# A change to a kernel

A Trainium2 kernel in raw Bass. Each change is traced through the code before it is run; then its result is given, and at the end why.

## The inputs

From the reference program:

~~~python
kernel_name = 'mk_xattn_ffn_d4_seqx_r8_31d0da'
~~~

The reference program's inputs, by name, type and shape:

~~~text
x: float32 [128, 64, 128]
ctx_768: float32 [128, 64, 96]
L0_xattn_Wq: float32 [128, 1024]
L0_xattn_Wk: float32 [96, 1024]
L0_xattn_Wv: float32 [96, 1024]
L0_xattn_Wo: float32 [1024, 128]
L0_xattn_bo: float32 [128]
L0_ffn_shared_w1: float32 [256, 128]
L0_ffn_shared_w2: float32 [128, 256]
L0_ffn_expert_w1: float32 [8, 256, 128]
L0_ffn_expert_w2: float32 [8, 128, 256]
L0_ffn_router_w: float32 [8, 128]
L0_ffn_ln_gamma: float32 [128]
L0_ffn_ln_beta: float32 [128]
L1_xattn_Wq: float32 [128, 128]
L1_xattn_bq: float32 [128]
L1_xattn_Wk: float32 [96, 128]
L1_xattn_bk: float32 [128]
L1_xattn_Wv: float32 [96, 128]
L1_xattn_bv: float32 [128]
L1_xattn_Wo: float32 [128, 128]
L1_xattn_bo: float32 [128]
L1_ffn_w1: float32 [128, 512]
L1_ffn_b1: float32 [512]
L1_ffn_w2: float32 [512, 128]
L1_ffn_b2: float32 [128]
L2_xattn_Wq: float32 [128, 1024]
L2_xattn_Wk: float32 [96, 1024]
L2_xattn_Wv: float32 [96, 1024]
L2_xattn_Wo: float32 [1024, 128]
L2_xattn_bo: float32 [128]
L2_ffn_m1: float32 [128, 64]
L2_ffn_m2: float32 [64, 8, 64]
L2_ffn_mb: float32 [8, 64]
L2_ffn_w1: float32 [128, 8, 64]
L2_ffn_w2: float32 [64, 8, 128]
L2_ffn_b2: float32 [128]
L3_xattn_w_q: float32 [128, 1024]
L3_xattn_w_k: float32 [96, 1024]
L3_xattn_w_v: float32 [96, 1024]
L3_xattn_w_out: float32 [1024, 128]
L3_xattn_b_out: float32 [128]
L3_ffn_gate_w: float32 [8, 128]
L3_ffn_experts_gate_up: float32 [8, 352, 128]
L3_ffn_experts_down: float32 [8, 128, 176]
L3_ffn_shared_gate_w: float32 [352, 128]
L3_ffn_shared_up_w: float32 [352, 128]
L3_ffn_shared_down_w: float32 [128, 352]
L3_ffn_shared_expert_gate_w: float32 [1, 128]
~~~

## The kernel

This version passes the check below. Parts that the changes do not touch are left out, as marked.

~~~python
from contextlib import ExitStack
import numpy as np
import concourse.bass as bass
from concourse import mybir
F32 = mybir.dt.float32
F32R = mybir.dt.float32r
ALU = mybir.AluOpType
ACT = mybir.ActivationFunctionType
AX = mybir.AxisListType
P = 128
D = 128
CTX = 96
# ... lines 13 to 16 left out
GT = G * P
EPS = 1e-5
class Core:
    def __init__(self, nc, ctx, dram):
# ... lines 21 to 28 left out
        self.xT = [sb(f"xT{s}", [P, GT]) for s in range(2)]
# ... lines 30 to 34 left out
        self.ident = sb("ident", [P, P])
# ... lines 36 to 38 left out
        self.psum = ctx.enter_context(nc.psum_tensor("bank", [P, 8, 512], F32))
        self.bank = [self.psum[:, i, :] for i in range(8)]
        self.ahead = Ahead(self, ctx)
class Ahead:
# ... lines 43 to 75 left out
    def quantise(self, dve):
# ... lines 77 to 89 left out
        for m, rows in ((0, 18), (1, 9)):
# ... lines 91 to 94 left out
            bc = (lambda rows, width: lambda a: a.unsqueeze(2).to_broadcast([P, rows, width]))(rows, width)
# ... lines 96 to 139 left out
def transpose_group(nc, pe, c, bank, j, xh_ready, xt_done):
    pe.wait_ge(xh_ready, j + 1)
    for t in range(G):
        last = nc.tensor.transpose(bank[:, t * P:(t + 1) * P], c.xh[:, t, :], c.ident[:, :])
    last.then_inc(xt_done, 1)
def keep_transposed(nc, act, c, bank, j, slot, xt_done, xT_ready, affine=None):
    act.wait_ge(xt_done, j + 1)
    if affine is None:
        nc.scalar.activation(c.xT[slot][:, :], bank[:, :], ACT.Copy).then_inc(xT_ready, 1)
    else:
        nc.scalar.activation(c.xT[slot][:, :], bank[:, :], ACT.Identity, scale=affine[:, 0:1], bias=affine[:, 1:2])\
            .then_inc(xT_ready, 1)
def split_transposed(nc, dve, c, j, slot, xT_ready, xT_split):
    dve.wait_ge(xT_ready, j + 1)
    nc.vector.tensor_copy(c.xT_hi[slot][:, :], c.xT[slot][:, :]).then_inc(xT_split, 1)
    dve.wait_ge(xT_split, 2 * j + 1)
    nc.vector.tensor_tensor(c.xT_lo[slot][:, :], c.xT[slot][:, :], c.xT_hi[slot][:, :].bitcast(F32), ALU.subtract)\
# ... lines 157 to 178 left out
def load_stream(c):
    nc = c.nc
    with ExitStack() as st:
# ... lines 182 to 185 left out
        with nc.Block() as block:
            @block.sync
            def _(sp):
# ... lines 189 to 191 left out
                sp.dma_start(c.ident[:, :], c.dram["ident"]).then_inc(ident_in, 16)
# ... lines 193 to 253 left out
def split_context(nc, pool, c, ct, ct_hi, ct_lo, j, slot, turn, ct_in, ct_split):
    pool.wait_ge(ct_in[slot], 16 * (turn + 1))
    nc.gpsimd.tensor_tensor(ct_hi[slot][:, :], ct[slot][:, :], c.one[0:CTX, :].to_broadcast([CTX, GT]), ALU.mult)\
        .then_inc(ct_split, 1)
    pool.wait_ge(ct_split, 2 * j + 1)
    nc.gpsimd.tensor_tensor(ct_lo[slot][:, :], ct[slot][:, :], ct_hi[slot][:, :].bitcast(F32), ALU.subtract)\
# ... lines 260 to 266 left out
def wide_attention(c, tag, heads, dh, scale):
    nc, dram = c.nc, c.dram
    K, Q, NS = CTX, heads // 4, NG * (heads // 4)
    paired = dh == SEQ
    rows = P if paired else K
    with ExitStack() as st:
# ... lines 273 to 286 left out
        ct_hi, ct_lo = ([sb(f"ct{n}{s}{tag}", [K, GT], F32R) for s in range(2)] for n in ("_hi", "_lo"))
# ... lines 288 to 302 left out
        max_ready, S_read, exp_done, total_ready, inv_ready, prob_ready = (
            sem(n) for n in ("max_ready", "S_read", "exp_done", "total_ready", "inv_ready", "prob_ready"))
# ... lines 305 to 314 left out
        def per_segment(a):
            return a.unsqueeze(2).to_broadcast([P, 16, SEQ])
        with nc.Block() as block:
# ... lines 318 to 330 left out
            def _(pool):
                for j in range(2):
                    split_context(nc, pool, c, ct, ct_hi, ct_lo, j, j, 0, ct_in, ct_split)
# ... lines 334 to 337 left out
                def group(i, slot, turn=None):
                    for k in range(Q):
                        if k or started(i, 1):
                            multiply(i * Q + k - 1, (slot * Q + k - 1) % 2)
                        if k == 1 and turn is not None:
                            split_context(nc, pool, c, ct, ct_hi, ct_lo, i + 1, 1 - slot, turn, ct_in, ct_split)
# ... lines 344 to 350 left out
            def _(pe):
# ... lines 352 to 370 left out
                def projection(m, i, slot, k, u, step):
                    x_parts = c.xT_hi[slot][:, :], c.xT_lo[slot][:, :]
                    ct_parts = ct_hi[slot][:, :], ct_lo[slot][:, :]
# ... lines 374 to 383 left out
                def value(m, slot, k, u, step):
                    tok = slice(u * P, (u + 1) * P)
                    weights = tuple(M[:, 4 * k:4 * k + 4, :].rearrange("p h d -> p (h d)") for M in (M_hi, M_lo))
                    product(nc, rot.bank(step, f"V{u}")[:, :], (ct_hi[slot][:, tok], ct_lo[slot][:, tok]), weights)\
                        .then_inc(V_done, 1)
                def transposed_probs(n, half, prob_slot, step):
                    if half == 0:
                        pe.wait_ge(prob_ready, n + 1)
                    for u in range(4):
                        cols = slice((4 * half + u) * P, (4 * half + u + 1) * P)
                        last = nc.tensor.transpose(rot.bank(step, f"T{half}")[:, u * P:(u + 1) * P],
                                                   prob[:, prob_slot, cols], c.ident[:, :])
# ... lines 396 to 487 left out
            def _(act):
# ... lines 489 to 521 left out
                def exponentials(n, prob_slot):
                    act.wait_ge(S_read, n + 2)
                    nc.scalar.activation(prob[:, prob_slot, :], prob[:, prob_slot, :], ACT.Exp).then_inc(exp_done, 1)
# ... lines 525 to 548 left out
            def _(dve):
# ... lines 550 to 584 left out
                def totals(n, prob_slot):
                    dve.wait_ge(exp_done, n + 1)
# ... lines 587 to 599 left out
                def finish(i):
                    xg = c.x[:, bass.ts(i, G), :]
                    dve.wait_ge(out_read, i + 2)
                    nc.vector.tensor_tensor(xg, xg, bo[:, :].unsqueeze(1).to_broadcast([P, G, D]), ALU.add)\
# ... lines 604 to 635 left out
def narrow_attention(c, tag, heads, dh, scale):
    nc, dram = c.nc, c.dram
    K, Q, R, W = CTX, 4, 4, dh + 1
    NS = NG * Q
    with ExitStack() as st:
# ... lines 641 to 643 left out
        wq_hi, wq_lo = sb("nwq_hi", [D, P], F32R), sb("nwq_lo", [D, P], F32R)
        wk_hi, wk_lo = sb("nwk_hi", [K, P], F32R), sb("nwk_lo", [K, P], F32R)
# ... lines 646 to 650 left out
        ct_hi, ct_lo = ([sb(f"nct{n}{s}", [K, GT], F32R) for s in range(2)] for n in ("_hi", "_lo"))
# ... lines 652 to 662 left out
        t_bank = c.bank[6:8]
# ... lines 664 to 670 left out
        max_ready, S_read, exp_done, inv_ready, out_ready = (
            sem(n) for n in ("max_ready", "S_read", "exp_done", "inv_ready", "out_ready"))
# ... lines 673 to 688 left out
        with nc.Block() as block:
# ... lines 690 to 697 left out
            def _(pool):
                nc.gpsimd.memset(values[:, :, :, :, :], 1.0).then_inc(ones_set, 1)
                split_context(nc, pool, c, ct, ct_hi, ct_lo, 0, 0, 0, ct_in, ct_split)
                def split_tokens(j, slot):
                    pool.wait_ge(xT_ready, j + 1)
                    nc.gpsimd.tensor_tensor(c.xT_hi[slot][:, :], c.xT[slot][:, :], c.one[:, :].to_broadcast([P, GT]),
                                            ALU.mult).then_inc(xT_split, 1)
                    pool.wait_ge(xT_split, 2 * j + 1)
                    nc.gpsimd.tensor_tensor(c.xT_lo[slot][:, :], c.xT[slot][:, :], c.xT_hi[slot][:, :].bitcast(F32),
                                            ALU.subtract).then_inc(xT_split, 1)
                def mask_queries(j, slot):
                    pool.wait_ge(q_kept, j + 1)
                    for k in range(Q):
                        nc.gpsimd.tensor_tensor(qm[:, slot, k, :], qT[:, :], band_mask[:, k:k + 1].to_broadcast([P, GT]),
                                                ALU.mult).then_inc(qm_ready, 1)
                def add_bias(j):
                    pool.wait_ge(sum_done, j + 1)
                    xg = c.x[:, bass.ts(j, G), :]
                    nc.gpsimd.tensor_tensor(xg, xg, bo_all[:, :].unsqueeze(1).to_broadcast([P, G, D]), ALU.add)\
                        .then_inc(x_done, 1)
                def group(i, slot, turn):
                    if turn is not None:
                        split_context(nc, pool, c, ct, ct_hi, ct_lo, i + 1, 1 - slot,
                                      turn, ct_in, ct_split)
                        split_tokens(i + 1, 1 - slot)
                    if started(i, 2):
                        add_bias(i - 2)
                    if turn is not None:
                        mask_queries(i + 1, 1 - slot)
                split_tokens(0, 0)
                pool.wait_ge(w_in, 16 * len(loads))
                mask_queries(0, 0)
                pool.wait_ge(bias_ready, 1)
                straight(group)
                add_bias(NG - 2)
                add_bias(NG - 1)
            @block.tensor
            def _(pe):
                def project_q(j, slot):
                    pe.wait_ge(xT_split, 2 * j + 2)
                    product(nc, t_bank[0][:, :], (wq_hi[:, :], wq_lo[:, :]), (c.xT_hi[slot][:, :], c.xT_lo[slot][:, :]))\
                        .then_inc(Q_done, 1)
                def project_k(j, slot, bank):
                    pe.wait_ge(ct_split, 2 * j + 2)
                    product(nc, bank[:, :], (wk_hi[:, :], wk_lo[:, :]), (ct_hi[slot][:, :], ct_lo[slot][:, :]))\
                        .then_inc(K_done, 1)
                def project_v(slot, bank):
                    for t in range(G):
                        last = nc.tensor.matmul(bank[:, t * P:(t + 1) * P], ct[slot][:, t * P:(t + 1) * P], wv[:, :],
                                                start=True, stop=True)
                    last.then_inc(V_done, 1)
                def turn_probs(n, half):
                    for u in range(4):
                        s = 4 * half + u
                        last = nc.tensor.transpose(t_bank[half][:, u * P:(u + 1) * P],
                                                   prob[:, n % 2, s * P:(s + 1) * P], c.ident[:, :])
                    last.then_inc(T_done, 1)
                def scores(k, slot):
                    for j in range(2):
                        for t in range(G):
                            for b in range(2):
                                tok = slice((2 * t + b) * SEQ, (2 * t + b + 1) * SEQ)
                                ctx = 4 * (t // 2) + 2 * b + t % 2
                                ctx = slice(ctx * SEQ, (ctx + 1) * SEQ)
                                for r in range(2):
                                    band = slice((2 * (k // 2) + r) * 32, (2 * (k // 2) + r + 1) * 32)
                                    col = (j * G + t) * SEQ
                                    last = nc.tensor.matmul(s_bank[k % 2][b * SEQ:(b + 1) * SEQ, r, col:col + SEQ],
                                                            qm[band, slot, 2 * (k % 2) + j, tok], kT[slot][band, ctx],
                                                            start=True, stop=True)
                    last.then_inc(S_done, 1)
                def output(k, slot):
                    for r in range(2):
                        for j in range(2):
                            for u in range(2):
                                for b in range(2):
                                    for t in range(2):
                                        head = head_of(k, r, j)
                                        col = (u * heads + head) * W
                                        last = nc.tensor.matmul(o_bank[b * SEQ:(b + 1) * SEQ, t, col:col + W],
                                                                probT[t * SEQ:(t + 1) * SEQ, 4 * r + 2 * j + u,
                                                                      b * SEQ:(b + 1) * SEQ],
                                                                values[t * SEQ:(t + 1) * SEQ, slot, 2 * u + b, head, :],
                                                                start=True, stop=True)
                    last.then_inc(O_done, 1)
                def turn_output(j):
                    pe.wait_ge(out_ready, j + 1)
                    for t in range(G):
                        last = nc.tensor.transpose(t_bank[1][:, t * P:(t + 1) * P],
                                                   out_n[:, t % 2, (t // 2) * P:(t // 2 + 1) * P], c.ident[:, :])
                    last.then_inc(OT_done, 1)
                def project_out(j):
                    pe.wait_ge(oT_kept, j + 1)
                    for t in range(G):
                        last = nc.tensor.matmul(t_bank[1][:, t * D:(t + 1) * D], oT[:, t * P:(t + 1) * P], wo[:, :],
                                                start=True, stop=True)
                    last.then_inc(Y_done, 1)
                def wait_for_t_banks(i, k, more):
                    m = i * Q + k
                    if more or k == 0:
                        pe.wait_ge((v_kept, xT_ready, k_kept, q_kept)[k], i + (1 if k == 0 else 2))
                    if not more or k == 1 or k == 2 or not started(i, 1):
                        if started(i, 1) or k > 2:
                            pe.wait_ge(T_kept, 2 * m - 4)
                    if k == 0 and started(i, 2):
# ... lines 803 to 811 stand in the diff
                        m = i * Q + k
                        older = k >= 2 or started(i, 1)
# ... lines 814 to 823 stand in the diff
                            pe.wait_ge(qm_ready, i * Q + 2 * k + 2)
                        if k == 0:
                            pe.wait_ge(k_kept, i + 1)
                        if older:
                            pe.wait_ge(S_read, m - 1)
                        scores(k, slot)
                        if older:
                            pe.wait_ge(T_kept, 2 * m - 2)
                        if k == 0 and more:
                            if not started(i, 1):
                                pe.wait_ge(q_kept, 1)
                            transpose_group(nc, pe, c, xt_bank, i + 1, xh_ready, xt_done)
                        if k == 1 and more:
                            if not started(i, 1):
                                pe.wait_ge(xT_ready, 2)
                            project_k(i + 1, 1 - slot, t_bank[0])
                        if k == 2 and more:
                            project_q(i + 1, 1 - slot)
                        if k == 3 and more:
                            project_v(1 - slot, t_bank[0])
                        if k == 2 and started(i, 1):
                            turn_output(i - 1)
                        if k == 3 and started(i, 1):
                            project_out(i - 1)
                        if older:
                            output((k - 2) % Q, slot if k >= 2 else 1 - slot)
                transpose_group(nc, pe, c, xt_bank, 0, xh_ready, xt_done)
                pe.wait_ge(w_in, 16 * len(loads))
                pe.wait_ge(ones_set, 1)
                nc.tensor.matmul(c.bank[4][:, 0:D], bv[:, :], wo[:, :], start=True, stop=True).then_inc(bias_done, 1)
                pe.wait_ge(w_split, 4)
                project_k(0, 0, t_bank[1])
                pe.wait_ge(xT_ready, 1)
                project_q(0, 0)
                pe.wait_ge(k_kept, 1)
                project_v(0, t_bank[1])
                pe.wait_ge(bias_ready, 1)
                straight(group)
                for n in (NS - 2, NS - 1):
                    pe.wait_ge(exp_done, n + 1)
                    pe.wait_ge(T_kept, 2 * n)
                    pe.wait_ge(sum_done, NG - 1)
                    turn_probs(n, 0)
                    turn_probs(n, 1)
                    pe.wait_ge(T_kept, 2 * n + 2)
                    output(n % Q, 1)
                turn_output(NG - 1)
                project_out(NG - 1)
            @block.scalar
            def _(act):
                scales.roots(act)
                act.wait_ge(scales.ready, 1)
                scale_group(nc, c, 0, xh_ready)
                keep_transposed(nc, act, c, xt_bank, 0, 0, xt_done, xT_ready)
                scale_group(nc, c, 1, xh_ready)
                act.wait_ge(w_in, 16 * len(loads))
                act.wait_ge(ones_set, 1)
                def keep_k(j, slot, bank):
                    act.wait_ge(K_done, j + 1)
                    nc.scalar.activation(kT[slot][:, :], bank[:, :], ACT.Identity, bias=bk[:, 0:1]).then_inc(k_kept, 1)
                def keep_q(j):
                    act.wait_ge(Q_done, j + 1)
                    if started(j, 1):
                        act.wait_ge(qm_ready, Q * j)
                    nc.scalar.activation(qT[:, :], t_bank[0][:, :], ACT.Identity, bias=bq[:, 0:1]).then_inc(q_kept, 1)
                def keep_v(j, slot, bank):
                    act.wait_ge(V_done, j + 1)
                    nc.scalar.activation(values[:, slot, :, :, 0:dh], bank[:, :].rearrange("p (t h d) -> p t h d", t=G, d=dh),
                                         ACT.Copy).then_inc(v_kept, 1)
                def keep_probs(n, half):
                    act.wait_ge(T_done, 2 * n + half + 1)
                    nc.scalar.activation(probT[:, 4 * half:4 * half + 4, :].rearrange("p s q -> p (s q)"),
                                         t_bank[half][:, :], ACT.Copy).then_inc(T_kept, 1)
                def exponentials(n, prob_slot):
                    act.wait_ge(S_read, n + 1)
                    nc.scalar.activation(prob[:, prob_slot, :], prob[:, prob_slot, :], ACT.Exp).then_inc(exp_done, 1)
                def keep_output(j):
                    act.wait_ge(OT_done, j + 1)
                    nc.scalar.activation(oT[:, :], t_bank[1][:, :], ACT.Copy).then_inc(oT_kept, 1)
                def group(i, slot, turn):
                    more = turn is not None
                    for k in range(Q):
# ... lines 906 to 917 left out
                        if k == 1 and more:
                            keep_k(i + 1, 1 - slot, t_bank[0])
                        if k == 3 and more:
                            keep_v(i + 1, 1 - slot, t_bank[0])
                        if k == 3 and ahead(i, 2):
                            scale_group(nc, c, i + 2, xh_ready)
                keep_k(0, 0, t_bank[1])
                keep_q(0)
                keep_v(0, 0, t_bank[1])
# ... lines 927 to 933 left out
            def _(dve):
                scales.compute(dve)
                dve.wait_ge(w_in, 16 * len(loads))
                for n, (w, hi, lo) in enumerate(((wq, wq_hi, wq_lo), (wk, wk_hi, wk_lo))):
# ... lines 938 to 943 left out
                def softmax(n, k):
# ... lines 945 to 950 left out
                    nc.vector.tensor_tensor(segments(prob[:, slot, :]), scores,
                                            neg_max[:, slot, :].unsqueeze(2).to_broadcast([P, 16, SEQ]), ALU.add)\
                        .then_inc(S_read, 1)
                def normalise_output(j):
                    dve.wait_ge(O_done, (j + 1) * Q)
                    o = o_bank[:, :, 0:2 * heads * W].rearrange("p t (g w) -> p t g w", w=W)
                    nc.vector.reciprocal(inv[:, :, :].unsqueeze(3), o[:, :, :, dh:W]).then_inc(inv_ready, 1)
                    dve.wait_ge(inv_ready, j + 1)
                    nc.vector.tensor_tensor(out_n[:, :, :].rearrange("p t (g d) -> p t g d", d=dh), o[:, :, :, 0:dh],
                                            inv[:, :, :].unsqueeze(3).to_broadcast([P, 2, 2 * heads, dh]), ALU.mult)\
                        .then_inc(out_ready, 1)
                def add_output(j):
                    dve.wait_ge(Y_done, j + 1)
                    xg = c.x[:, bass.ts(j, G), :]
                    nc.vector.tensor_tensor(xg, t_bank[1][:, :].rearrange("p (t d) -> p t d", t=G), xg, ALU.add)\
# ... lines 966 to 995 left out
class Experts:
# ... lines 997 to 1005 left out
    def run(self, load_weights, prepare_dve, complete_dve, prepare_pe, between_roots, prepare_act, route, weights, weights_at,
# ... lines 1007 to 1034 left out
        with nc.Block() as block:
# ... lines 1036 to 1050 left out
            def _(pe):
# ... lines 1052 to 1068 left out
                def group(i, slot, first):
                    pe.wait_ge(xT_split, 2 * i + 2)
                    for t in range(G):
                        last = nc.tensor.matmul(xr_bank[:, t * R:(t + 1) * R], c.xT[slot][:, t * P:(t + 1) * P],
# ... lines 1073 to 1124 left out
            def _(dve):
# ... lines 1126 to 1130 left out
                def add(i, slot, ex):
# ... lines 1132 to 1135 left out
                    nc.vector.tensor_tensor(out, y_bank[ex % NY][:, :].rearrange("p (t d) -> p t d", t=G),
                                            self.gates[:, slot, :, ex:ex + 1].to_broadcast([P, G, D]), ALU.mult)\
# ... lines 1138 to 1145 left out
                def group(i, slot, first):
# ... lines 1147 to 1152 left out
                    nc.vector.tensor_tensor(shifted[:, :, :], logits[:, :, 0:8],
                                            self.top[:, :].unsqueeze(2).to_broadcast([P, G, 8]), ALU.subtract)\
# ... lines 1155 to 1182 left out
def first_of_largest(nc, ch, values, order, largest, eq, key_max):
    def bc(a):
        return a[:, :].unsqueeze(2).to_broadcast([P, G, 8])
    return [
        lambda: ch.link(nc.vector.reduce_max(largest[:, :], values[:, :, 0:8], AX.X)),
        lambda: ch.link(nc.vector.tensor_tensor(eq[:, :, :], values[:, :, 0:8], bc(largest), ALU.is_equal)),
        lambda: ch.link(nc.vector.tensor_tensor(eq[:, :, :], eq[:, :, :],
                                                order[:, :].unsqueeze(1).to_broadcast([P, G, 8]), ALU.mult)),
# ... lines 1191 to 1193 left out
def softmax8(nc, ch, e, probs, total):
    return [
        lambda: ch.link(nc.vector.reduce_sum(total[:, :], e[:, :, 0:8], AX.X)),
        lambda: ch.link(nc.vector.reciprocal(total[:, :], total[:, :])),
        lambda: ch.link(nc.vector.tensor_tensor(probs[:, :, :], e[:, :, 0:8],
                                                total[:, :].unsqueeze(2).to_broadcast([P, G, 8]), ALU.mult)),
    ]
def ternary_moe(c):
# ... lines 1202 to 1204 left out
    with ExitStack() as st:
# ... lines 1206 to 1224 left out
        def prepare_pe(pe):
            c.ahead.quantised_all(pe)
            for m in range(2):
                for b, chunks in enumerate(batches):
# ... lines 1229 to 1231 left out
                    for u, n in enumerate(chunks):
                        last = nc.tensor.transpose(c.bank[k % 2][:, u * P:(u + 1) * P], c.ahead.quant[m][:, n, :],
                                                   c.ident[:, :])
# ... lines 1235 to 1246 left out
        def route(nc, ch, e, slot):
            return softmax8(nc, ch, e, probs, total) + first_of_largest(nc, ch, probs, order, largest, eq, key_max) + [
                lambda: ch.link(nc.vector.tensor_tensor(x.gates[:, slot, :, 1:9], eq[:, :, :],
                                                        largest[:, :].unsqueeze(2).to_broadcast([P, G, 8]), ALU.mult)),
# ... lines 1251 to 1253 left out
def gated_moe(c):
    nc, dram = c.nc, c.dram
    C, F, R, LAG, SLOTS = 14, 126, 9, 4, 5
    with ExitStack() as st:
# ... lines 1258 to 1277 left out
        gate_bank, up_bank, g_bank, yT_bank, bank = c.bank[0:2], c.bank[2:4], c.bank[4:6], c.bank[6], c.bank[7]
# ... lines 1279 to 1294 left out
        with nc.Block() as block:
# ... lines 1296 to 1305 left out
            def _(pool):
                nc.gpsimd.memset(gates[:, :, :], 0.0).then_inc(gates_zero, 1)
                pool.wait_ge(c.ahead.experts_in, 64)
                nc.gpsimd.tensor_tensor(owner[:, :, :].rearrange("p n f -> p (n f)"),
                                        c.ahead.owner.rearrange("p n f -> p (n f)"),
                                        c.one[0:CTX, :].to_broadcast([CTX, C * F]), ALU.mult).then_inc(owner_kept, 1)
                def split_hi(j, slot):
                    pool.wait_ge(xT_ready, j + 1)
                    nc.gpsimd.tensor_tensor(c.xT_hi[slot][:, :], c.xT[slot][:, :], c.one[:, :].to_broadcast([P, GT]), ALU.mult)\
                        .then_inc(xT_split, 1)
                def split_lo(j, slot):
                    pool.wait_ge(xT_split, 2 * j + 1)
                    nc.gpsimd.tensor_tensor(c.xT_lo[slot][:, :], c.xT[slot][:, :], c.xT_hi[slot][:, :].bitcast(F32),
# ... lines 1319 to 1337 left out
            def _(pe):
                def router(j, slot):
                    pe.wait_ge(xT_ready, j + 1)
                    for s in range(G):
                        last = nc.tensor.matmul(bank[:, s * R:(s + 1) * R], c.xT[slot][:, s * P:(s + 1) * P], WR[:, :],
                                                start=True, stop=True)
                    last.then_inc(router_done, 1)
                def turn_gates(j):
                    pe.wait_ge(chain, (j + 1) * 20)
                    for s in range(G):
                        last = nc.tensor.transpose(bank[0:CTX, s * P:(s + 1) * P], gates[:, s, :], c.ident[:, :])
# ... lines 1349 to 1384 left out
                def turn_output(i):
                    pe.wait_ge(yT_kept, i + 1)
                    for s in range(G):
                        last = nc.tensor.transpose(bank[:, s * P:(s + 1) * P], yT[:, s * P:(s + 1) * P], c.ident[:, :])
# ... lines 1389 to 1484 left out
            def _(dve):
# ... lines 1486 to 1491 left out
                def shift_logits(j):
# ... lines 1493 to 1498 left out
                    nc.vector.tensor_tensor(shifted[:, :, :], logits[:, :, 0:8],
                                            top[:, :].unsqueeze(2).to_broadcast([P, G, 8]), ALU.subtract)\
# ... lines 1501 to 1569 left out
def piecewise_ffn(c):
    nc, dram = c.nc, c.dram
    N, LAG = 4, 3
    with ExitStack() as st:
# ... lines 1574 to 1581 left out
        y, y_grid = sb("py", [P, G, D]), sb("py_grid", [P, G, D])
# ... lines 1583 to 1595 left out
        with nc.Block() as block:
# ... lines 1597 to 1611 left out
            def _(pe):
# ... lines 1613 to 1619 left out
                def hidden(i, n, slot):
# ... lines 1621 to 1623 left out
                    nc.tensor.matmul(h_bank[n % 2][:, :], w1[:, n * P:(n + 1) * P], c.xT[slot][:, :],
                                     start=True, stop=True).then_inc(H_done, 1)
                def interpolate(i, n):
# ... lines 1627 to 1629 left out
                    nc.tensor.matmul(y_bank[n % 2][:, :], c.ident[:, :], G0[:, n, :], start=True, stop=False)
# ... lines 1631 to 1661 left out
            def _(act):
# ... lines 1663 to 1667 left out
                nc.scalar.activation(four[:, :], c.ident[:, :], ACT.Copy, scale=4.0).then_inc(four_set, 1)
# ... lines 1669 to 1713 left out
            def _(dve):
# ... lines 1715 to 1735 left out
                def add_bias(i, slot):
# ... lines 1737 to 1739 left out
                    nc.vector.tensor_tensor(y[:, :, :], o_bank[slot][:, :].rearrange("p (t d) -> p t d", t=G),
                                            b2[:, :].unsqueeze(1).to_broadcast([P, G, D]), ALU.add).then_inc(out_read, 1)
# ... lines 1742 to 1769 left out
def masked_ffn(c):
    nc, dram = c.nc, c.dram
    DL, F, PARTS = 64, 512, 8
    with ExitStack() as st:
# ... lines 1774 to 1800 left out
        with nc.Block() as block:
# ... lines 1802 to 1821 left out
            def _(pe):
# ... lines 1823 to 1832 left out
                def low_rank(i, slot):
                    pe.wait_ge(xT_ready, i + 1)
                    nc.tensor.matmul(lr_bank[0:DL, :], m1[:, :], c.xT[slot][:, :], start=True, stop=True)\
# ... lines 1836 to 1842 left out
                def turn(i, t):
# ... lines 1844 to 1846 left out
                    for f in range(4):
                        last = nc.tensor.transpose(eqT_bank[:, f * P:(f + 1) * P], marks[:, f * P:(f + 1) * P], c.ident[:, :])
                    last.then_inc(turned, 1)
                def hidden(i, t, slot):
                    pe.wait_ge(relu_ready, i * G + t + 1)
                    for f in range(4):
                        last = nc.tensor.matmul(mid_bank[t % 2][:, f * P:(f + 1) * P], w1[:, f * P:(f + 1) * P],
                                                c.xT[slot][:, t * P:(t + 1) * P], start=True, stop=True)
# ... lines 1855 to 1930 left out
            def _(dve):
                scales.compute(dve)
                dve.wait_ge(w_in, 16 * len(loads))
                def per_part(a):
                    return a.unsqueeze(2).to_broadcast([P, PARTS, F // PARTS])
# ... lines 1936 to 1957 left out
                def finish(i):
                    dve.wait_ge(sum_done, i + 2)
                    xg = c.x[:, bass.ts(i, G), :]
                    nc.vector.tensor_tensor(xg, xg, b2[:, :].unsqueeze(1).to_broadcast([P, G, D]), ALU.add)\
# ... lines 1962 to 1997 left out
def build(nc, dram, only=None):
# ... lines 1999 to 2006 left out
        if only not in (None, "fL3"):
            store_stream(c)
def lay_out(inp):
    a = {k: np.asarray(v) for k, v in inp.items()}
    o = {
        "x": a["x"].reshape(NT, P, D).transpose(1, 0, 2),
        "ctxP": a["ctx_768"].reshape(NG * 2, 2, 2, SEQ, CTX).transpose(0, 2, 1, 3, 4).reshape(NT * P, CTX).T,
        "ident": np.eye(P, dtype=np.float32),
# ... lines 2015 to 2071 left out
~~~

## The check

Each version is built for the chip and then run in the instruction-level simulator with its race detector on. The run must end, and the outputs must be finite and agree with the reference within bounds. A version can fail by a data race, a semaphore race, a deadlock, NaN or inf, wrong values, a read of memory that it has not written, or a refusal by the build. The simulator fills memory that was never written with NaN and refuses most reads of bytes that still belong to an earlier tile. The race detector takes semaphore waits and drains, with what follows from them, as order. Queue order serves between TensorE's matmuls and transposes, except in the row-tile case below; on another engine it does not order a compute instruction's write after an earlier compute instruction's read, whatever the distance. It also counts as data races, when nothing orders them, two engines on one PSUM bank and 32-partition quadrant, reads included; two matmuls from different row tiles of one tiling mode into one bank and quadrant; and two Pool instructions in which different Q7 cores both read or both write the same 16 partitions, the cores being counted from each operand's start partition. A wait on an engine's compute instruction covers its earlier compute instructions. Most reads of SBUF or PSUM bytes last written under another tensor's name are refused, padding included.

## Change 1, to the kernel above

~~~diff
--- before.py
+++ after.py
@@ -803,9 +803,9 @@
                         pe.wait_ge(sum_done, i - 1)
                     if k == 3 and started(i, 1):
                         pe.wait_ge(oT_kept, i)
-                def keep_busy(times):
+                def keep_busy(times, bank=c.bank[5]):
                     for _ in range(times):
-                        nc.tensor.matmul(c.bank[5][:, :], c.ident[:, :], c.xT[0][:, :], start=True, stop=True)
+                        nc.tensor.matmul(bank[:, :], wk_hi[:, :], ct_hi[0][:, :], start=True, stop=True)
                 def group(i, slot, turn):
                     more = turn is not None
                     for k in range(Q):
@@ -814,10 +814,12 @@
                         if not older:
                             keep_busy(4 if k == 0 else 3)
                         if older:
-                            pe.wait_ge(exp_done, m - 1)
                             if k == 2 and not started(i, 1):
                                 pe.wait_ge(v_kept, 1)
                             wait_for_t_banks(i, k, more)
+                            if k == 3:
+                                keep_busy(2, t_bank[0])
+                            pe.wait_ge(exp_done, m - 1)
                             turn_probs(k, 0)
                             turn_probs(k, 1)
                         if k < 2:
~~~

### Trace

1. Hunk 1 gives `keep_busy` a `bank` argument (default `c.bank[5]`). Its operands change from `c.ident`/`c.xT[0]` to `wk_hi` [96,128] and `ct_hi[0]` [96,512]. Hunk 2 moves `pe.wait_ge(exp_done, m - 1)` below `wait_for_t_banks` and adds `keep_busy(2, t_bank[0])` at k == 3 of every group. `t_bank[0]` is `c.bank[6]`.

2. Are the operands legal? Both are F32R in SBUF with contraction 96. Output is [128,512] fp32, exactly one 2 KiB bank. `product` already multiplies the same pair in `project_k`. Legal.

3. Are they written before the first read? The PE prologue does `pe.wait_ge(w_split, 4)`, and `project_k(0, 0, t_bank[1])` waits `ct_split` >= 2. The first `keep_busy` comes later, in group 0 at k = 0. Both tensors are written by then.

4. Is bank 6 free at k == 3? In group 0, m = 3: `wait_for_t_banks` with more true waits `q_kept` >= 2, so ACT has drained `project_q(1)` from `t_bank[0]`. Since k > 2, the `T_kept` branch is entered only if `not more` or `not started(i, 1)`; for i = 0 it waits `T_kept` >= 2. For a middle group, i = 2, m = 11: iteration m = 10 already waited `T_kept` >= 18 before `output`, covering the probabilities it turned (n = 8), and `q_kept` >= 4 covers the projection. In the last group `T_kept` >= 2m - 4 holds directly. No ACT read of bank 6 is outstanding.

5. Does the junk survive in bank 6? `turn_probs(k, 0)` follows on TensorE, where matmuls complete in program order, and its four 128-column transposes overwrite all 512 columns. No wrong value arises.

6. Does the moved `exp_done` wait open anything? It still precedes both `turn_probs`, the readers of `prob`. The waits now ahead of it concern earlier work (`q_kept`, `T_kept`, `v_kept`, and so on), which the same queue had to meet anyway. No cycle appears.

7. Who next writes `ct_hi[0]` after the new k == 3 read? Pool does, in `split_context(..., i + 1, 1 - slot, ...)`. Take odd i = 1: Pool's group 1 writes context 2 into slot 0. PE's `project_k(2)` at k = 1 waits `ct_split` >= 6, so the read at k = 3 follows that write. The following write is for context 4. Its load must replace `ct[0]`, which `project_v(2)` reads after `keep_busy` at that same k = 3. A load waiting for that reader's `V_done` would cover the read.

8. Even i = 0: PE reads `ct_hi[0]` at k = 3 of group 0. The next writer is context 2 in slot 0, first in Pool's group 1. What holds Pool there? Its previous item is `mask_queries(1, 1)`, with `pool.wait_ge(q_kept, 2)`. `keep_q(1)` waits `Q_done` >= 2, from `project_q(1)` at k = 2 of group 0. That is before the k = 3 `keep_busy`. Moreover PE itself waits `q_kept` >= 2 just before the new matmuls, so that increment cannot follow them. Pool's earlier waits are older still: `xT_ready` >= 2, and no `add_bias` yet.

9. Could `pool.wait_ge(ct_in[slot], 16 * (turn + 1))` supply the order? The load of context 2 overwrites `ct[0]`. Its readers are Pool's split of context 0 and `project_v(0, t_bank[1])`, which sits in the prologue. The load's own wait is in left-out lines. The reuse needs only `V_done` >= 1, which also precedes the read. A wait on `V_done` >= 2 or something later would close the gap, and no printed dependency calls for one.

10. Before the change, `ct_hi[0]` was last read for context 0 by `project_k(0)`, before `project_v(0)`, so `V_done` >= 1 covered it. The new k = 3 read extends its life by a group. Pool's `ALU.mult` into `ct_hi[0]` and the PE read thus have no path between them. The same recurs for other even groups with a context i + 2.

11. Are the group-0 uses at k = 0 and 1 safe? They precede `project_q(1)` on PE, whose `Q_done` leads through `q_kept` to Pool's later write. Ordered. `wk_hi` is written once in its DVE split, before these reads.

12. Weighing: bank 6, legality, initialisation and the moved wait all close. The write-after-read on `ct_hi[0]` between Pool and TensorE stays open, and the race detector should report it on its first pass, at group 0 against context 2. The results may well be right, since the matmul output is discarded. The remaining doubt is the unseen wait on the context load. Forecast: a data race.

Verdict before the run: it fails with a data race (chance of passing: 17 in 100).

### Result

The version failed with a data race.

~~~text
RaceCondition: Single-core race (core 0)
READ(nct_hi0) without proper synchronization with prior op WRITE(nct_hi0) which is Pool instruction #220, but this READ is only synchronized with Pool instructions through #215.
Prior Instruction I-10608 :  PL TensorTensor wait:S[ct_in0_L1]>=32 out=[dt.float32r@nct_hi0_set:[[512, 96], [1, 512]]] in=[dt.float32@nct0_set:[[512, 96], [1, 512]], dt.float32@one_set:[[1, 96], [0, 512]]] op=AluOpType.mult  update:S[ct_split_L1]++1
Current Instruction I-11015 :  PE Matmult wait:S[T_kept_L1]>=2 out=[dt.float32@bank_set+3072:[[4096, 128], [1, 512]]] in=[dt.float32r@nct_hi0_set:[[512, 96], [1, 512]], dt.float32r@nwk_hi_set:[[128, 96], [1, 128]]] start_tensor_calc=True stop_tensor_calc=True tile_size=(128, 128) tile_position=(0, 0) 
~~~

## Trying a fix

Step 8 found it. The write of `nct_hi0` awaiting `ct_in0_L1` >= 32 is context 2's split; the PE read into `bank_set+3072`, awaiting `T_kept_L1` >= 2, is group 0's k == 3 `keep_busy`. A repair must read the slot whose next overwrite a later `project_q` orders: `1 - slot`.

~~~diff
--- before.py
+++ after.py
@@ -804,7 +804,7 @@
                     if k == 3 and started(i, 1):
                         pe.wait_ge(oT_kept, i)
-                def keep_busy(times, bank=c.bank[5]):
+                def keep_busy(times, bank=c.bank[5], ct_slot=0):
                     for _ in range(times):
-                        nc.tensor.matmul(bank[:, :], wk_hi[:, :], ct_hi[0][:, :], start=True, stop=True)
+                        nc.tensor.matmul(bank[:, :], wk_hi[:, :], ct_hi[ct_slot][:, :], start=True, stop=True)
                 def group(i, slot, turn):
                     more = turn is not None
@@ -819,5 +819,5 @@
                             wait_for_t_banks(i, k, more)
                             if k == 3:
-                                keep_busy(2, t_bank[0])
+                                keep_busy(2, t_bank[0], 1 - slot)
                             pe.wait_ge(exp_done, m - 1)
                             turn_probs(k, 0)
~~~

In group i, `project_k(i + 1)` has already waited for the split of `ct_hi[1 - slot]`. Pool overwrites that slot with context i + 3 only after `q_kept` >= i + 3, hence after `project_q(i + 2)` on PE, which follows the new read. The last group reads context i - 1, which has no later split. No count or allocation changes. The small remaining risk is a second fault in left-out lines. Chance of passing: 92 in 100.

The patched version passed the check.

The run confirms that reading `ct_hi[1 - slot]` removes the race with no added wait; the patched version was not run on a chip. The patch cures the fault and gives up nothing: both fillers and the moved `exp_done` wait stay. "A repair must read the slot" is too strong: filler operands that are not rewritten, such as `wq_hi`, or a wait before Pool's split on something after the read would also close the race.

## Why change 1 failed

The rule, from the check, is that a read and a write of the same bytes on two engines need an order made of waits or drains, with what follows from them, even when the product of the read is discarded.

Before the change, the printed PE reads of `ct_hi` were those of `project_k`. The next `project_q` follows them in the PE queue, and its `Q_done` reaches Pool through `q_kept` before Pool's next split into that slot. The last `project_q` that Pool waits for before its split of context i + 2 is `project_q(i + 1)`, at k == 2 of group i. The k == 3 read of `ct_hi[0]` in an even group i came after it.

On a chip results should survive (not run). The product is discarded: `turn_probs(k, 0)` overwrites all 512 columns of bank 6 in TensorE program order, and PE and Pool have separate SBUF ports.

The trace in hindsight. The cause was reached. Steps 8 and 10 decided it and hold. Step 12 words it as "write-after-read", while the simulator met the write first; the unordered pair is the same. Step 9 rested on the left-out load wait, and the message settles that doubt: no order joined the two accesses. The patched version keeps the moved `exp_done` wait and the k == 3 fillers in `t_bank[0]`, which supports steps 4 to 6. It also keeps the fillers on `ct_hi[0]` at k = 0 and 1, which supports step 11.

To carry over. When a filler matmul is given new operands or a later place, check that waits or drains order each operand's last write before the new read and its next write, if there is one, after it, even if the product is thrown away.
